# A change to a kernel

A Trainium2 kernel in Tile. Each change is traced through the code before it is run; then its result is given, and at the end why.

## The inputs

From the reference program:

~~~python
kernel_name = 'mk_adaln_attn_ffn_d1_seqx_r4_589c89'
~~~

The reference program's inputs, by name, type and shape:

~~~text
x: float32 [8, 512, 256]
fside_16xSxS_0: float32 [16, 512, 512]
cond_64: float32 [8, 64]
mask_BxS_bk0: bool [8, 512]
L0_cond_g_in: float32 [256]
L0_cond_null_attn_bias: float32 [16]
L0_cond_Wq: float32 [256, 1024]
L0_cond_Wkv: float32 [256, 128]
L0_cond_Wo: float32 [1024, 256]
L0_cond_g_out: float32 [256]
L0_attn_Wq: float32 [256, 256]
L0_attn_bq: float32 [256]
L0_attn_Wdown: float32 [256, 64]
L0_attn_bdown: float32 [64]
L0_attn_Wup: float32 [64, 512]
L0_attn_bup: float32 [512]
L0_attn_Wout: float32 [256, 256]
L0_attn_bout: float32 [256]
L0_cond2_wt: float32 [8, 256]
L0_cond2_wg: float32 [8, 64]
L0_cond2_w_gate: float32 [8, 256, 128]
L0_cond2_w_up: float32 [8, 256, 128]
L0_cond2_w_down: float32 [8, 128, 256]
L0_cond2_sw_gate: float32 [256, 256]
L0_cond2_sw_up: float32 [256, 256]
L0_cond2_sw_down: float32 [256, 256]
L0_ffn_in_proj_w: float32 [768, 256]
L0_ffn_in_proj_b: float32 [768]
L0_ffn_out_proj_w: float32 [256, 256]
L0_ffn_out_proj_b: float32 [256]
L0_ffn_ln1_g: float32 [256]
L0_ffn_ln1_b: float32 [256]
L0_ffn_ln2_g: float32 [256]
L0_ffn_ln2_b: float32 [256]
L0_ffn_w_group: float32 [256, 4]
L0_ffn_b_group: float32 [4]
L0_ffn_w_expert: float32 [4, 256, 2]
L0_ffn_b_expert: float32 [4, 2]
L0_ffn_w1: float32 [8, 256, 512]
L0_ffn_b1: float32 [8, 512]
L0_ffn_w2: float32 [8, 512, 256]
L0_ffn_b2: float32 [8, 256]
~~~

## The kernel

This version passes the check below. Parts that the changes do not touch are left out, as marked.

~~~python
from contextlib import ExitStack
from itertools import chain
import concourse.bass as bass
import concourse.tile as tile
from concourse import mybir
from concourse.masks import make_identity
from concourse._compat import with_exitstack
F32 = mybir.dt.float32
U8 = mybir.dt.uint8
I32 = mybir.dt.int32
AF = mybir.ActivationFunctionType
ALU = mybir.AluOpType
AX = mybir.AxisListType
PSUM = bass.MemoryType.PSUM
P = 128
B, S, D = 8, 512, 256
NT = S // P
KD = D // P
H = 16
DH = 64
HD = 16
E = 8
F = 512
EPS = 1e-5
MASKED = -1.0e30
TILE_BITS = 8
TILE = 1 << TILE_BITS
TILES = (B * S - E) // TILE + E
ROW = 2 * D + 16
GB = 2
TILE1_BITS = 7
TILE1 = 1 << TILE1_BITS
TILES1 = ((2 * GB * S - E) // TILE1 + E + 1) // 2 * 2
# ... lines 34 to 36 left out
def tile_adaln_attn_ffn(ctx: ExitStack, tc: tile.TileContext, a: dict, out: bass.AP):
    nc = tc.nc
    def bc(ap, axis, n):
        v = ap.unsqueeze(axis)
        shape = list(v.shape)
        shape[axis] = n
        return v.to_broadcast(shape)
# ... lines 44 to 48 left out
    def weave(main, side, n):
        for _ in main:
            for _ in range(n):
                next(side, None)
        for _ in side:
# ... lines 54 to 74 left out
        return mv, rs
    def rows_of(vec, n=P):
        return vec.partition_broadcast(n)
    def cols_of(vec):
        return vec.rearrange("(k p) -> p k", p=P)
    mid = ctx.enter_context(tc.tile_pool(name="mid", bufs=1, reuse_waits="tile"))
# ... lines 81 to 97 stand in the diff
    with nc.allow_non_contiguous_dma(reason="narrow rows"):
        nc.sync.dma_start(w_chosen, a["w_route"].rearrange("(k p) n -> p k n", p=P))
    br_bc = mid.tile([P, 12], F32, name="br_bc", tag="br_bc")
    nc.scalar.dma_start(br_bc, rows_of(a["b_route"]))
    before = mid.tile([P, P], F32, name="before", tag="before")
    nc.gpsimd.memset(before, 1.0)
    nc.gpsimd.affine_select(
        out=before, in_=before, pattern=[[1, P]], compare_op=ALU.is_gt, fill=0.0, base=0, channel_multiplier=-1
    )
    every = mid.tile([P, P], F32, name="every", tag="every")
    nc.gpsimd.memset(every, 1.0)
    token_id = mid.tile([P, B, NT], I32, name="token_id", tag="token_id")
    nc.gpsimd.iota(token_id, pattern=[[P, B * NT]], base=0, channel_multiplier=1)
    e_base = mid.tile([P, E], F32, name="e_base", tag="e_base")
# ... lines 112 to 121 stand in the diff
    nc.gpsimd.memset(sofar1, 0.0)
    tile_no = mid.tile([P, max(TILES, TILES1)], F32, name="tile_no", tag="tile_no")
    nc.gpsimd.iota(
        tile_no,
        pattern=[[1, max(TILES, TILES1)]],
        base=0,
        channel_multiplier=0,
        allow_small_or_imprecise_dtypes=True,
# ... lines 130 to 136 stand in the diff
        nc.tensor.matmul(bank, every, total, start=True, stop=True)
        count = small([P, E], "count")
        nc.vector.tensor_copy(count, bank)
        n_i = small([P, E], "n_i", I32)
        nc.vector.tensor_scalar(n_i, count, size - 1.0, None, ALU.add)
        nc.vector.tensor_scalar(n_i, n_i, bits, None, ALU.arith_shift_right)
        n_t = small([P, E], "n_t")
# ... lines 144 to 160 stand in the diff
        nc.vector.tensor_tensor(of_t, is_e, bc(first, 1, n), ALU.mult)
# ... lines 162 to 173 stand in the diff
        return t
    def oh_wload(name, src, cols):
        n = src.shape[0] // P
        return oh_load(name, [P, n, cols], src.rearrange("(k p) n -> p k n", p=P))
    OH_STEPS = 29
    oh_w = {}
    def load_oh():
        with nc.allow_non_contiguous_dma(reason="small vectors by partition"):
# ... lines 182 to 194 left out
        its = list(its)
# ... lines 196 to 204 left out
    oh_done = [0] * B
    def over_heads():
        while oh_todo:
            yield from one_over_heads(*oh_todo.pop(0))
    def one_over_heads(i, b, row=None):
        def bank(shape, name):
            return oh_ps[-1].tile(shape, F32, name=name, tag="m")
        if row is None:
            rows = slice(b * S + i * P, b * S + (i + 1) * P)
            cn = ohp.tile([P, D], F32, name="cn", tag="cn", bufs=2)
            nc.sync.dma_start(cn, cn_d[rows, :])
            xi = ohp.tile([P, D], F32, name="xi", tag="xi", bufs=2)
            nc.sync.dma_start(xi, a["x"][b, i * P : (i + 1) * P, :])
        else:
            cn = row
        yield
        pct = bank([P, KD, P], "pct")
        for k in range(KD):
            nc.tensor.transpose(pct[:, k, :], cn[:, k * P : (k + 1) * P], ident)
        cT = ohp.tile([P, KD, P], F32, name="cT", tag="cT")
# ... lines 225 to 227 left out
        qk = ohp.tile([P, 2, H, HD], F32, name="qk", tag="qk")
        pq = bank([P, D], "pq_h")
# ... lines 230 to 232 left out
        pl = bank([64, P], "pl")
        for k in range(KD):
            nc.tensor.matmul(pl, oh_w["awd"][:, k, :], cT[:, k, :], start=(k == 0), stop=(k == KD - 1))
        lat = ohp.tile([64, P], F32, name="lat", tag="lat")
# ... lines 237 to 250 left out
        at = ohp.tile([P, H, H], F32, name="at", tag="at")
        oh = ohp.tile([P, H, HD], F32, name="oh", tag="oh", bufs=2)
        def products(dst, of):
            prs = {}
            for c in range(11):
                if c < 8:
                    pr = prs[c] = ohp.tile([P, 2, 16, 16], F32, name="pr", tag="prod", bufs=4)
# ... lines 258 to 267 left out
        nc.scalar.activation(at, at, AF.Exp, scale=HD**-0.5)
# ... lines 269 to 279 left out
        ohT = ohp.tile([P, KD, P], F32, name="ohT", tag="ohT")
        nc.scalar.copy(ohT, poT)
        px = bank([P, D], "px")
        for k in range(KD):
            nc.tensor.matmul(px, ohT[:, k, :], oh_w["awout"][:, k, :], start=(k == 0), stop=(k == KD - 1))
        if row is not None:
            pin(nc.vector.tensor_tensor(row, px, oh_w["bout"], ALU.add))
# ... lines 287 to 289 left out
        xo = ohp.tile([P, D], F32, name="xo", tag="xo", bufs=1)
        pin(nc.vector.tensor_tensor(xo, px, xi, ALU.add))
        nc.sync.dma_start(rows_d[rows, 0:D], xo)
        r = b % GB * S + i * P
        nc.sync.dma_start(x1_d[b // GB][r : r + P, :], xo)
# ... lines 295 to 298 left out
    early_keys = aw.tile([1, B, LAST * P], U8, name="early_keys", tag="early_keys")
    nc.sync.dma_start(early_keys, a["mask"][:, 0 : LAST * P].unsqueeze(0))
    kept_i = aw.tile([1, 1], I32, name="kept", tag="kept")
    nc.vector.tensor_reduce(kept_i, early_keys, AX.XY, ALU.max)
# ... lines 303 to 309 left out
    with nc.allow_non_contiguous_dma(reason="small vectors by partition"):
# ... lines 311 to 323 left out
    for k in range(KD):
        for g in range(2):
            pr = ohp.tile([P, 8, DH], F32, name="wn_pr", tag="prod", bufs=4)
            nc.vector.tensor_tensor(
                pr,
                wq[:, k, g * 512 : (g + 1) * 512].rearrange("p (h d) -> p h d", h=8),
                bc(nk_bc, 1, 8),
                ALU.mult,
            )
            nc.vector.tensor_reduce(
                wn[:, k, g].rearrange("p j hh -> p hh j"),
                pr.rearrange("p (hh j) d -> p hh j d", j=2),
                AX.X,
                ALU.add,
            )
    def hand_over(i, b, pc, mv, rs):
        cn = ohp.tile([P, D], F32, name="cn_out", tag="cn", bufs=2)
        nc.vector.tensor_scalar(cn, pc, mv[:, 0, 0:1], rs[:, 0:1], ALU.subtract, ALU.mult)
        nc.sync.dma_start(cn_d[b * S + i * P : b * S + (i + 1) * P, :], cn)
# ... lines 343 to 348 stand in the diff
            bp_ = ph.enter_context(tc.tile_pool(name="a_bias", bufs=5, reuse_waits="tile"))
            wk = ph.enter_context(tc.tile_pool(name="a_wk", bufs=2, reuse_waits="tile"))
            ps_s = ph.enter_context(tc.tile_pool(name="a_ps_s", bufs=2, space=PSUM))
            ps_t = ph.enter_context(tc.tile_pool(name="a_ps_t", bufs=2, space=PSUM))
            ps_o = ph.enter_context(tc.tile_pool(name="a_ps_o", bufs=2, space=PSUM))
            ps_m = ph.enter_context(tc.tile_pool(name="a_ps_m", bufs=2, space=PSUM))
            oh_ps.append(ps_m)
            def wtile(shape, name):
                return wp.tile(shape, F32, name=name, tag=name)
# ... lines 358 to 364 left out
            steps = [(i, bp) for i in range(NT) for bp in range(B // 2)]
# ... lines 366 to 369 left out
            nc.vector.tensor_reduce(sel_j, sela.rearrange("p (h c) -> p c h", h=4), AX.X, ALU.max)
            sel_h = wtile([8, 4], "sel_h")
            nc.vector.tensor_reduce(sel_h, sela.rearrange("p (h c) -> p h c", h=4), AX.X, ALU.max)
            kT = [kvp.tile([65, S], F32, name=f"kT{b}", tag=f"kT{b}") for b in range(B)]
            vs = [kvp.tile([P, NT, DH], F32, name=f"v{b}", tag=f"v{b}") for b in range(B)]
            for b in range(B):
                m8 = ohp.tile([65, S], U8, name="m8", tag="prod", bufs=4)
# ... lines 377 to 387 left out
            def cut_bias(i, gjs):
                for g, j in gjs:
                    d = bias[i, g, j][:, :, i * P :]
                    nc.gpsimd.affine_select(
                        out=d,
                        in_=d,
                        pattern=[[0, 4], [-1, P]],
                        compare_op=ALU.is_ge,
                        fill=MASKED,
                        base=0,
                        channel_multiplier=1,
                    )
            ready = {}
            def prepare(n):
                i, bp = steps[n]
                xp = x_pairs.pop(n)
# ... lines 404 to 406 left out
                for t in range(2):
                    nc.vector.tensor_scalar(
                        xh[:, t, :], xp[:, t, :], mv[:, t, 0:1], rs[:, t : t + 1], ALU.subtract, ALU.mult
# ... lines 410 to 415 left out
                xT = wk.tile([P, KD, 2 * P], F32, name="xT", tag="xT")
# ... lines 417 to 455 left out
            def queries(n, g):
                xT = ready[n][0]
# ... lines 458 to 476 left out
            def open_unit(x):
                n, g, bl = units[x]
# ... lines 479 to 483 left out
            def score(x, j, h):
                n, g, bl = units[x]
# ... lines 486 to 525 left out
            def apply(x, kt):
                n, g, bl = units[x]
# ... lines 528 to 540 left out
            def normalize(x):
                n, g, bl = units[x]
# ... lines 543 to 560 left out
            def divide(x):
                n, g, bl = units[x]
                f = state.pop(x)
                if g == 0:
                    oTs[n, bl] = wk.tile([P, 8, P], F32, name="oT", tag="oT", bufs=3)
# ... lines 566 to 568 left out
            def finish(x):
                n, g, bl = units[x]
# ... lines 571 to 604 left out
            def chores(x):
                n, g, bl = units[x]
                i, bp = steps[n]
                u = 2 * g + bl
                one, k = [], 0
# ... lines 610 to 624 left out
                two = iter(())
                if u == 0:
                    if n + 2 < len(steps):
                        load_x(n + 2)
                    two = queries(n, 1)
                    k += 2
                    if n + 1 < len(steps):
                        two = chain(two, prepare(n + 1))
                        k += 5
                elif u == 1 and n + 1 < len(steps):
                    two = queries(n + 1, 0)
# ... lines 636 to 643 left out
            for x, (n, g, bl) in enumerate(units):
                n_t = 2 * (steps[n][0] + 1)
# ... lines 646 to 687 left out
    def late_keys():
        with ExitStack() as ph:
            wp = ph.enter_context(tc.tile_pool(name="l_w", bufs=1, reuse_waits="tile"))
# ... lines 691 to 694 left out
            ps_m = ph.enter_context(tc.tile_pool(name="l_ps_m", bufs=2, space=PSUM))
            oh_ps.append(ps_m)
            tail = slice(LAST * P, S)
            PAIRS = B // 2
# ... lines 699 to 708 left out
            for g in range(2):
                for j in range(2):
                    nc.sync.dma_start(bias[:, g, j], bias_v[g, j, tail, :, tail])
                    nc.gpsimd.affine_select(
                        out=bias[:, g, j],
                        in_=bias[:, g, j],
                        pattern=[[0, 4], [-1, P]],
                        compare_op=ALU.is_ge,
                        fill=MASKED,
                        base=0,
                        channel_multiplier=1,
# ... lines 720 to 723 left out
            qTs = [
                [[wp.tile([65, 4, 2 * P], F32, name=f"qT{u}{g}{j}", tag=f"qT{u}{g}{j}") for j in range(2)] for g in range(2)]
# ... lines 726 to 733 left out
            pn = ps_m.tile([P, D], F32, name="pn", tag="m")
# ... lines 735 to 739 left out
            row = wp.tile([P, D], F32, name="row", tag="row")
# ... lines 741 to 758 left out
            def prepare(bp):
# ... lines 760 to 770 left out
                xT = wk.tile([P, KD, 2 * P], F32, name="xT", tag="xT")
# ... lines 772 to 832 left out
            def score(x, j):
                bp, g, bl = units[x]
# ... lines 835 to 871 left out
            def quotients(x):
                f = state[x]
                rc = f["rc"]
                nc.vector.tensor_tensor(rc, f["ngm"], f["ns"], ALU.subtract)
# ... lines 876 to 878 left out
                for j in range(2):
                    nc.vector.tensor_tensor(f[j], f[j], bc(rc[:, j, :], 2, P), ALU.mult)
# ... lines 881 to 887 left out
            def apply(x):
                bp, g, bl = units[x]
                f = state.pop(x)
                po = ps_o.tile([P, 4 * P], F32, name="po", tag="o")
                for j in range(2):
                    nc.tensor.matmul(
                        po[j * DH : (j + 1) * DH, :], vs[:, 2 * bp + bl, :], f["pT", j], start=True, stop=True
                    )
                if g == 0:
                    oTs[bp, bl] = wk.tile([P, 8, P], F32, name="oT", tag="oT")
                nc.scalar.copy(oTs[bp, bl][:, 4 * g : 4 * g + 4, :].rearrange("p h q -> p (h q)"), po)
            def finish(x):
                bp, g, bl = units[x]
                if g == 0:
                    return
                oT = oTs.pop((bp, bl))
                pc = ps_m.tile([P, D], F32, name="pc", tag="m")
# ... lines 905 to 908 left out
                hand_over(LAST, 2 * bp + bl, pc, mv, rs)
            side = over_heads_here()
            prep = chain.from_iterable(prepare(bp) for bp in range(PAIRS))
            for _ in range(9):
                next(prep)
            def aside(n):
                for _ in range(n):
# ... lines 916 to 921 stand in the diff
                    aside(2)
                    if 0 < x <= n:
                        turn(x - 1, j)
                    aside(2)
                    if x % 4 < 3:
                        for _ in range((2, 2, 1)[x % 4] if j else (2, 1, 1)[x % 4]):
# ... lines 928 to 936 left out
            for _ in over_heads():
                pass
    kept = nc.values_load(kept_i, min_val=0, max_val=1)
    with tc.If(kept != 0) as arms:
        any_keys()
    assert not oh_todo and sum(oh_done) == NT * B - (B - BESIDE)
    oh_done[:] = [0] * B
    with arms.Else():
        late_keys()
    assert not oh_todo and sum(oh_done) == NT * B - (B - BESIDE)
    shared.close()
    oh_ps.clear()
    oh_todo += [(LAST, b) for b in range(BESIDE, B)]
    def transposed(pool, ps, src, tag, bufs=1, ps_tag="t"):
        dst = pool.tile([P, KD, S], F32, name=tag, tag=tag, bufs=bufs)
        for k in range(KD):
            pt = ps.tile([P, NT, P], F32, name="pt_" + tag, tag=ps_tag)
            for t in range(NT):
                nc.tensor.transpose(pt[:, t, :], src[:, t, k * P : (k + 1) * P], ident)
            copy(k, dst[:, k, :], pt.rearrange("p t q -> p (t q)"))
        return dst
    def first_max(pool, src, rank, tag, oh):
        p, n, w = src.shape
        m = pool.tile([p, n], F32, name="fm_m" + tag, tag="fm_m" + tag)
        nc.vector.tensor_reduce(m, src, AX.X, ALU.max)
        nc.vector.tensor_tensor(oh, src, bc(m, 2, w), ALU.is_equal)
        nc.vector.tensor_tensor(oh, oh, bc(rank, 1, n), ALU.mult)
        r = pool.tile([p, n], F32, name="fm_r" + tag, tag="fm_r" + tag)
        nc.vector.tensor_reduce(r, oh, AX.X, ALU.max)
        nc.vector.tensor_tensor(oh, oh, bc(r, 2, w), ALU.is_equal)
        return m
    def choose(wk, ps, tag, xT):
        pl = ps.tile([P, NT, 12], F32, name="pl_g", tag=tag)
        for t in range(NT):
            for k in range(KD):
                nc.tensor.matmul(
                    pl[:, t, :], xT[:, k, t * P : (t + 1) * P], w_chosen[:, k, :], start=(k == 0), stop=(k == KD - 1)
                )
        gl = wk.tile([P, NT, 4], F32, name="gl", tag="gl", bufs=1)
        nc.vector.tensor_tensor(gl, pl[:, :, 0:4], bc(br_bc[:, 0:4], 1, NT), ALU.add)
        el = wk.tile([P, NT * 4, 2], F32, name="el", tag="el", bufs=1)
        nc.vector.tensor_tensor(
            el.rearrange("p (t g) e -> p t (g e)", t=NT), pl[:, :, 4:12], bc(br_bc[:, 4:12], 1, NT), ALU.add
# ... lines 980 to 1000 left out
    def alone(dma, key, why):
        tc.declare_no_dep(dma.ins, group=key, reason=why)
        tc.add_to_no_dep_group(key, dma.ins)
    def hand_on_to(wk, ps, tag, b, xr):
        xT = transposed(wk, ps, xr[:, :, 0:D], "x2T", ps_tag=tag)
# ... lines 1006 to 1011 left out
        for t in range(NT):
            nc.vector.tensor_tensor(sofar[:, t + 1, :], sofar[:, t, :], oe[:, t, :], ALU.add)
        pr = ps.tile([P, NT, E], F32, name="pr_r", tag=tag)
        nc.tensor.matmul(pr, before, oe, start=True, stop=False)
        nc.tensor.matmul(pr, every, sofar[:, 0:NT, :], start=False, stop=True)
        place = wk.tile([P, NT, E], F32, name="place", tag="place", bufs=1)
        nc.vector.tensor_tensor(place, pr, bc(e_base, 1, NT), ALU.add)
        nc.vector.tensor_tensor(place, place, oe, ALU.mult)
        pf = wk.tile([P, NT], F32, name="pf", tag="pf", bufs=1)
        nc.vector.tensor_reduce(pf, place, AX.X, ALU.add)
        pi = wk.tile([P, NT], I32, name="pi", tag="pi")
        nc.vector.tensor_copy(pi, pf)
        nc.vector.tensor_copy(sofar[:, 0, :], sofar[:, NT, :])
        for t in range(NT):
            sc = nc.gpsimd.indirect_dma_start(
                out=ids_d,
                out_offset=bass.IndirectOffsetOnAxis(ap=pi[:, t : t + 1], axis=0),
                in_=token_id[:, b, t : t + 1],
                in_offset=None,
                bounds_check=E * B * S - 1,
                oob_is_err=False,
            )
            alone(sc, "ids", "no two tokens have one place")
        yield
    with ExitStack() as ph:
        wp = ph.enter_context(tc.tile_pool(name="b_w", bufs=1, reuse_waits="tile"))
        wk = ph.enter_context(tc.tile_pool(name="b_wk", bufs=2, reuse_waits="tile"))
        ps_s = ph.enter_context(tc.tile_pool(name="b_ps_s", bufs=2, space=PSUM))
        ps_o = ph.enter_context(tc.tile_pool(name="b_ps_o", bufs=1, space=PSUM))
        ps_m = ph.enter_context(tc.tile_pool(name="b_ps_m", bufs=3, space=PSUM))
        def load(name, shape, src, eng=None):
            t = wp.tile(shape, F32, name=name, tag=name)
# ... lines 1044 to 1048 left out
        with nc.allow_non_contiguous_dma(reason="small vectors by partition"):
            wtT = wload("wtT", a["wtT"], E)
            wgT = load("wgT", [64, E], a["wgT"], nc.scalar)
            gT = load("gT", [64, B], a["condT"], nc.scalar)
# ... lines 1053 to 1059 left out
        wv = wp.tile([P, KD, H, HD], F32, name="wv", tag="wv")
        bv_bc = wp.tile([P, H, HD], F32, name="bv_bc", tag="bv_bc")
        with nc.allow_non_contiguous_dma(reason="values without their padding"):
# ... lines 1063 to 1068 left out
            )
        wop = wload("wop", a["wo_pad"], D)
        VW = HD + 1
        v_sets = [wp.tile([P, NT, H * VW + 32 - VW], F32, name=f"v{u}", tag=f"v{u}") for u in range(3)]
        for t_ in v_sets:
            nc.gpsimd.memset(t_, 1.0)
# ... lines 1075 to 1089 stand in the diff
            gb = wk.tile([64, P], F32, name="gb", tag="gb", bufs=1)
            nc.vector.tensor_copy(gb, gT[:, b : b + 1].to_broadcast([64, P]))
            pl = ps_m.tile([P, NT, E], F32, name="pl_r", tag="m")
            for t in range(NT):
                for k in range(KD):
                    nc.tensor.matmul(
                        pl[:, t, :], xT[:, k, t * P : (t + 1) * P], wtT[:, k, :], start=(k == 0), stop=False
# ... lines 1097 to 1099 left out
            nc.vector.tensor_reduce(m, pl, AX.X, ALU.max)
            sc = wk.tile([P, NT, E], F32, name="r_sc", tag="r_sc")
            nc.vector.tensor_tensor(sc, pl, bc(m, 2, E), ALU.subtract)
            nc.scalar.activation(sc, sc, AF.Exp, scale=0.5)
            nc.vector.tensor_reduce(m, sc, AX.X, ALU.add)
# ... lines 1105 to 1114 stand in the diff
            m2 = first_max(wk, s2, rank8, "2", oc[:, 1])
            den = wk.tile([P, NT], F32, name="r_den", tag="r_den")
            nc.vector.tensor_tensor(den, m1, m2, ALU.add)
            nc.vector.tensor_scalar(den, den, 1e-20, None, ALU.add)
            nc.vector.reciprocal(den, den)
            nc.vector.tensor_tensor(mw[:, 0], m1, den, ALU.mult)
            nc.vector.tensor_tensor(mw[:, 1], m2, den, ALU.mult)
            both_e = wk.tile([P, NT, E], F32, name="r_o", tag="r_o")
            nc.vector.tensor_tensor(both_e, oc[:, 0], oc[:, 1], ALU.add)
            yield
            sf = sofar1[:, q]
            for t in range(NT):
                nc.vector.tensor_tensor(sf[:, t + 1, :], sf[:, t, :], both_e[:, t, :], ALU.add)
# ... lines 1128 to 1197 stand in the diff
                    for u in range(2):
# ... lines 1199 to 1205 stand in the diff
                    for c in range(2):
                        for k in range(KD):
                            nc.tensor.matmul(
                                pg[:, c, u, :], w[:, u, c, k, :], xT[:, k, u, :], start=(k == 0), stop=(k == KD - 1)
                            )
                hh = hs[j] = wk.tile([P, 2, P], F32, name="hh1", tag="hh1")
                nc.scalar.mul(hh, pg[:, 0], 0.01)
# ... lines 1213 to 1219 stand in the diff
                    nc.tensor.matmul(py[:, u, :], hh[:, u, :], wd[:, u, :], start=True, stop=True)
                y1 = wk.tile([P, 2, D], F32, name="y1", tag="y1")
# ... lines 1222 to 1246 stand in the diff
            narrow(PAIRS - 1)
            yield
        def gated(xT, wg_, wu_):
            pg = ps_m.tile([P, S], F32, name="pg", tag="m")
            for k in range(KD):
                nc.tensor.matmul(pg, wg_[:, k, :], xT[:, k, :], start=(k == 0), stop=(k == KD - 1))
# ... lines 1253 to 1256 left out
            pu = ps_m.tile([P, S], F32, name="pu", tag="m")
            for k in range(KD):
                nc.tensor.matmul(pu, wu_[:, k, :], xT[:, k, :], start=(k == 0), stop=(k == KD - 1))
# ... lines 1260 to 1262 left out
        kone = wp.tile([P, 1], F32, name="kone", tag="kone")
        nc.vector.tensor_reduce(
            kone, selb.rearrange("p (h r) -> p h r", h=4)[:, :, 0], AX.X, ALU.add
        )
        nc.vector.tensor_tensor(bkp, bkp, kone.to_broadcast([P, 4]), ALU.add)
        nmz = [wp.tile([P, NT, P], F32, name=f"nmz{u}", tag=f"nmz{u}") for u in range(2)]
        for t_ in nmz:
            nc.gpsimd.memset(t_, 0.0)
        def hand_on(b, xr):
# ... lines 1272 to 1295 stand in the diff
                hc = yield from gated(xT, swg[:, :, c * P : (c + 1) * P], swu[:, :, c * P : (c + 1) * P])
                hs.append(hc)
            yg = {}
            for u in range(2):
                pd = ps_m.tile([P, 2, D], F32, name="pd", tag="m")
# ... lines 1301 to 1308 left out
            for t in range(NT + 2):
                if t < NT:
                    yg[t] = wk.tile([P, 2, D], F32, name="yg", tag="yg", bufs=3)
                    for c in range(2):
                        nc.gpsimd.indirect_dma_start(
                            out=yg[t][:, c, :],
                            out_offset=None,
                            in_=y1_d[grp],
                            in_offset=bass.IndirectOffsetOnAxis(ap=yi[:, c, t : t + 1], axis=0),
                            bounds_check=TILES1 * TILE1 - 1,
                            oob_is_err=False,
                        )
                if t > 1:
                    for c in range(2):
                        yt = y[:, t - 2, :]
                        pin(
                            nc.vector.scalar_tensor_tensor(
                                yt, yg[t - 2][:, c, :], mw[:, c, t - 2 : t - 1], yt, ALU.mult, ALU.add
# ... lines 1327 to 1330 left out
        def project(n):
# ... lines 1332 to 1334 left out
            pq = ps_m.tile([P, S], F32, name="pq_s", tag="m")
# ... lines 1336 to 1340 left out
            pk = ps_m.tile([P, S], F32, name="pk_s", tag="m")
            for k in range(KD):
                nc.tensor.matmul(pk, wkp[:, k, gs], yT[:, k, :], start=(k == 0), stop=(k == KD - 1))
            kk = ks[n] = wk.tile([P, S], F32, name="k_s", tag="k_s", bufs=3)
            nc.scalar.activation(kk, pk, AF.Identity, bias=bkp[:, g : g + 1])
            yield
# ... lines 1347 to 1353 stand in the diff
            yield
            for u in range(2):
                pv = ps_m.tile([P, 2, D], F32, name="pv_s", tag="m")
                for t in range(2):
                    q = (2 * u + t) * P
# ... lines 1359 to 1372 left out
        def heads(pr):
            return [slice(hd * 32, hd * 32 + 32) for hd in (2 * pr, 2 * pr + 1)]
        def greatest(n, t, pr):
            pss = ps_s.tile([P, 2, S], F32, name="pss", tag="s")
            for u, r in enumerate(heads(pr)):
# ... lines 1378 to 1380 left out
            return lambda: nc.vector.tensor_reduce(
                nmz[n % 2].rearrange("p t (h r) -> p t h r", h=4)[:, t, 2 * pr : 2 * pr + 2, HD],
                pss,
                AX.X,
# ... lines 1385 to 1387 left out
        def augment(n):
            pm = ps_m.tile([P, NT, P], F32, name="pm", tag="m")
# ... lines 1390 to 1393 left out
        def weigh(n, c, pr):
            pst = ps_s.tile([P, 2, S], F32, name="pst", tag="s")
            for u, r in enumerate(heads(pr)):
# ... lines 1397 to 1399 left out
            pT = weights[n, c, pr] = wk.tile([P, 2, S], F32, name="pT_s", tag="pT_s", bufs=3)
            return lambda: nc.scalar.activation(pT, pst, AF.Exp)
        def both(m, t, n, c, pr):
            after = []
            if m < 4 * B:
                after.append(greatest(m, t, pr))
            if n >= 0:
                after.append(weigh(n, c, 1 - pr))
# ... lines 1408 to 1410 left out
        def gather(n, c):
# ... lines 1412 to 1414 left out
            ws = [weights.pop((n, c, pr)) for pr in range(2)]
# ... lines 1416 to 1424 left out
        for t_ in ones_over:
            nc.gpsimd.memset(t_, 0.0)
        def divide(n):
# ... lines 1428 to 1431 left out
            row = lambda t: t.rearrange("(h r) q -> h r q", h=4)[:, HD]
# ... lines 1433 to 1478 left out
        for _ in chain(route(0), route(1), mixture(0), begin(0), project(0), project(1)):
# ... lines 1480 to 1484 left out
        for j in range(8 + LEAD):
            n, i, pr = half(j)
# ... lines 1487 to 1492 left out
        for q in range(B // GB):
            plan.append((64 * q + 16, begin(2 * q + 1), BEGIN))
            if q + 1 < B // GB:
                plan += [(None, route(GB * q + GB + u), ROUTE) for u in range(GB)]
                plan.append((None, mixture(q + 1), MIX))
                plan.append((64 * q + 48, begin(2 * q + 2), BEGIN))
        side, goals, total = [], [], 0
        for by, it, n in plan:
            side.append(it)
            total += n
            if by is not None:
                goals.append((by, total))
# ... lines 1505 to 1507 left out
        for j in range(halves):
            n, i, pr = half(j)
# ... lines 1510 to 1513 left out
            assert pm == pr
            both(m, t, n, i, pr)
            for _ in range(3 + j % 2):
                next(late, None)
            if j % 8 == 8 - LEAD and n + 1 < 4 * B:
                augment(n + 1)
            if j % 8 in (1, 2):
                if j % 8 == 1:
                    after = project(n + 2) if n + 2 < 4 * B else iter(())
# ... lines 1523 to 1528 left out
            while done < due - 1e-6:
                assert next(side, "end") != "end"
                done += 1
            if pr == 0 and i:
# ... lines 1533 to 1537 left out
        assert done == total and next(side, "end") == "end"
        for _ in chain(over, end(B - 1)):
            pass
    with ExitStack() as ph:
        wp = ph.enter_context(tc.tile_pool(name="c_w", bufs=1, reuse_waits="tile"))
        wk = ph.enter_context(tc.tile_pool(name="c_wk", bufs=2, reuse_waits="tile"))
# ... lines 1544 to 1546 left out
        b1c = wp.tile([P, E, 4], F32, name="b1c", tag="b1c")
        with nc.allow_non_contiguous_dma(reason="small vectors by partition"):
            nc.scalar.dma_start(b1c, a["b1"].rearrange("e (c p) -> p e c", p=P))
        g2_bc = wp.tile([P, D], F32, name="g2_bc", tag="g2_bc")
        nc.scalar.dma_start(g2_bc, rows_of(a["ln2_g"]))
        b2_bc = wp.tile([P, D], F32, name="b2_bc", tag="b2_bc")
        nc.scalar.dma_start(b2_bc, rows_of(a["ln2_b"]))
        def small(shape, name, dtype=F32):
            return wp.tile(shape, dtype, name=name, tag=name)
        xgs = [small([P, TILE // P, ROW], f"xg{u}") for u in range(4)]
# ... lines 1557 to 1563 stand in the diff
        def fetch(j):
            e = nc.sync.value_load(steer[0:1, 0, j : j + 1], min_val=0, max_val=E - 1)
            r0 = nc.sync.value_load(steer[0:1, 1, j : j + 1], min_val=0, max_val=places - TILE)
            ids = wk.tile([P, U], I32, name="ids_j", tag="ids_j", bufs=6)
            with nc.allow_non_contiguous_dma(reason="a number for each row"):
                nc.sync.dma_start(ids, ids_d[bass.ds(r0, TILE), :].rearrange("(u p) o -> p (u o)", p=P))
            xg = xgs[j % len(xgs)]
            for u in range(U):
                nc.gpsimd.indirect_dma_start(
                    out=xg[:, u, :],
                    out_offset=None,
                    in_=rows_d,
                    in_offset=bass.IndirectOffsetOnAxis(ap=ids[:, u : u + 1], axis=0),
                    bounds_check=B * S - 1,
                    oob_is_err=False,
                )
            w1 = wk.tile([P, KD, F], F32, name="w1", tag="w1", bufs=3)
            nc.sync.dma_start(w1, a["w1"][bass.ds(e, 1)].rearrange("e (k p) f -> p (e k) f", p=P))
            w2 = wk.tile([P, 4, D], F32, name="w2", tag="w2", bufs=3)
            nc.sync.dma_start(w2, a["w2"][bass.ds(e, 1)].rearrange("e (c p) d -> p (e c) d", p=P))
            b2 = wk.tile([P, D], F32, name="b2", tag="b2", bufs=3)
            nc.sync.dma_start(b2, a["b2"][bass.ds(e, 1), :].rearrange("e d -> (e d)").partition_broadcast(P))
            bsel = wk.tile([P, 4, E], F32, name="bsel", tag="bsel", bufs=3)
            nc.vector.tensor_tensor(
                bsel, b1c.rearrange("p e c -> p c e"), bc(is_e[:, j, :], 1, 4), ALU.mult
            )
            b1 = wk.tile([P, 4], F32, name="b1", tag="b1", bufs=3)
            nc.vector.tensor_reduce(b1, bsel, AX.X, ALU.add)
            tiles[j] = ids, xg, w1, w2, b2, b1
        xTs, hs = {}, {}
        def turn(j):
            xg = tiles[j][1]
            xT = xTs[j] = wk.tile([P, KD, TILE], F32, name="xTj", tag="xTj", bufs=2)
            pt = ps_t.tile([P, KD, U, P], F32, name="pt_j", tag="t")
            for k in range(KD):
                for u in range(U):
                    nc.tensor.transpose(pt[:, k, u, :], xg[:, u, D + k * P : D + (k + 1) * P], ident)
            copy(j, xT.rearrange("p k q -> p (k q)"), pt.rearrange("p k u q -> p (k u q)"))
        def widen(j):
            _, _, w1, _, _, b1 = tiles[j]
            xT = xTs.pop(j)
            h = hs[j] = wk.tile([P, 4, TILE], F32, name="h_e", tag="h_e", bufs=3)
            for c in range(4):
                ph_ = ps_h.tile([P, TILE], F32, name="ph", tag="h")
                for k in range(KD):
                    nc.tensor.matmul(
                        ph_, w1[:, k, c * P : (c + 1) * P], xT[:, k, :], start=(k == 0), stop=(k == KD - 1)
# ... lines 1611 to 1615 left out
        def close(j):
            ids, xg, _, w2, b2, _ = tiles.pop(j)
            h = hs.pop(j)
            py = ps_y.tile([P, U, D], F32, name="py", tag="y")
# ... lines 1620 to 1638 left out
            for u in range(U):
                sc = nc.gpsimd.indirect_dma_start(
                    out=out_f,
                    out_offset=bass.IndirectOffsetOnAxis(ap=ids[:, u : u + 1], axis=0),
                    in_=z[:, u, :],
                    in_offset=None,
                    bounds_check=B * S - 1,
                    oob_is_err=False,
# ... lines 1647 to 1660 left out
def _arrays(i):
# ... lines 1662 to 1731 left out
    sel = np.zeros((2, 4, 4, 2, DH), f32)
# ... lines 1733 to 1754 left out
~~~

## The check

Each version is built for the chip and then run in the instruction-level simulator with its race detector on. The run must end, and the outputs must be finite and agree with the reference within bounds. A version can fail by a data race, a semaphore race, a deadlock, NaN or inf, wrong values, a read of memory that it has not written, or a refusal by the build. The simulator fills memory that was never written with NaN and refuses most reads of bytes that still belong to an earlier tile. Tile gives a tile its slot at its first write; tiles of one tag take their slots in the order in which the code first writes them, while other ready work may be reordered; a deadlock over slots is found when the kernel is built. The race detector takes semaphore waits and drains, with what follows from them, as order. Queue order serves between TensorE's matmuls and transposes, except in the row-tile case below; on another engine it does not order a compute instruction's write after an earlier compute instruction's read, whatever the distance. It also counts as data races, when nothing orders them, two engines on one PSUM bank and 32-partition quadrant, reads included; two matmuls from different row tiles of one tiling mode into one bank and quadrant; and two Pool instructions in which different Q7 cores both read or both write the same 16 partitions, the cores being counted from each operand's start partition. A wait on an engine's compute instruction covers its earlier compute instructions. Most reads of SBUF or PSUM bytes last written under another tensor's name are refused, padding included.

## Change 1, to the kernel above

~~~diff
--- before.py
+++ after.py
@@ -81,17 +81,10 @@
     dram = ctx.enter_context(tc.tile_pool(name="dram", bufs=1, space=bass.MemoryType.DRAM))
     places = E * B * S + TILES * TILE
     ids_d = dram.tile([places, 1], I32, name="ids", tag="ids")
-    none = mid.tile([P, places // P], I32, name="none", tag="none")
-    nc.gpsimd.memset(none, B * S)
-    nc.sync.dma_start(ids_d.rearrange("(p n) o -> p (n o)", p=P), none)
     rows_d = dram.tile([B * S, ROW], F32, name="rows", tag="rows")
-    places1 = E * GB * S + TILES1 * TILE1
-    assert places1 % P == 0
-    ids1_d, x1_d, y1_d = [], [], []
+    xs_d = dram.tile([TILES1 * TILE1, D], F32, name="xs", tag="xs")
+    x1_d, y1_d = [], []
     for q in range(B // GB):
-        t = dram.tile([places1, 1], I32, name=f"ids1{q}", tag=f"ids1{q}")
-        nc.sync.dma_start(t.rearrange("(p n) o -> p (n o)", p=P), none[:, 0 : places1 // P])
-        ids1_d.append(t)
         x1_d.append(dram.tile([GB * S, D], F32, name=f"x1_{q}", tag=f"x1_{q}"))
         y1_d.append(dram.tile([TILES1 * TILE1, D], F32, name=f"y1_{q}", tag=f"y1_{q}"))
     w_chosen = mid.tile([P, KD, 12], F32, name="wr", tag="wr")
@@ -112,10 +105,6 @@
     nc.gpsimd.iota(
         e_base, pattern=[[B * S, E]], base=0, channel_multiplier=0, allow_small_or_imprecise_dtypes=True
     )
-    e_base1 = mid.tile([P, E], F32, name="e_base1", tag="e_base1")
-    nc.gpsimd.iota(
-        e_base1, pattern=[[GB * S, E]], base=0, channel_multiplier=0, allow_small_or_imprecise_dtypes=True
-    )
     sofar = mid.tile([P, NT + 1, E], F32, name="sofar", tag="sofar")
     nc.gpsimd.memset(sofar, 0.0)
     sofar1 = mid.tile([P, B // GB, NT + 1, E], F32, name="sofar1", tag="sofar1")
@@ -130,7 +119,7 @@
     )
     e_no = mid.tile([P, E], F32, name="e_no", tag="e_no")
     nc.gpsimd.iota(e_no, pattern=[[1, E]], base=0, channel_multiplier=0, allow_small_or_imprecise_dtypes=True)
-    def table(pool, bank, total, base, n, bits, name):
+    def table(pool, bank, total, n, bits, name, base=None):
         def small(shape, what, dtype=F32):
             return pool.tile(shape, dtype, name=name + what, tag=name + what, bufs=1)
         size = float(1 << bits)
@@ -144,17 +133,21 @@
         nc.vector.tensor_copy(n_t, n_i)
         end_t = small([P, E], "end_t")
         nc.vector.tensor_tensor_scan(end_t, every[:, 0:E], n_t, 0.0, ALU.mult, ALU.add)
+        lead = small([P, E], "lead")
+        nc.vector.tensor_tensor(lead, end_t, n_t, ALU.subtract)
+        nc.vector.tensor_scalar(lead, lead, size, None, ALU.mult)
         past = small([P, n, E], "past")
         no = tile_no[:, 0:n]
         nc.vector.tensor_tensor(past, bc(end_t, 1, n), bc(no, 2, E), ALU.is_le)
         t_e = small([P, n], "t_e")
         nc.vector.tensor_reduce(t_e, past, AX.X, ALU.add)
         nc.vector.tensor_scalar(t_e, t_e, float(E - 1), None, ALU.min)
+        steer = small([P, 2, n], "steer", I32)
+        nc.vector.tensor_copy(steer[:, 0, :], t_e)
+        if base is None:
+            return steer, None, lead
         is_e = past
         nc.vector.tensor_tensor(is_e, bc(e_no, 1, n), bc(t_e, 2, E), ALU.is_equal)
-        lead = small([P, E], "lead")
-        nc.vector.tensor_tensor(lead, end_t, n_t, ALU.subtract)
-        nc.vector.tensor_scalar(lead, lead, size, None, ALU.mult)
         first = small([P, E], "first")
         nc.vector.tensor_tensor(first, base, lead, ALU.subtract)
         of_t = small([P, n, E], "of_t")
@@ -162,12 +155,17 @@
         t_start = small([P, n], "t_start")
         nc.vector.tensor_reduce(t_start, of_t, AX.X, ALU.add)
         nc.vector.scalar_tensor_tensor(t_start, no, size, t_start, ALU.mult, ALU.add)
-        steer = small([P, 2, n], "steer", I32)
-        nc.vector.tensor_copy(steer[:, 0, :], t_e)
         nc.vector.tensor_copy(steer[:, 1, :], t_start)
-        return steer, is_e, first
+        return steer, is_e, lead
     ohp = ctx.enter_context(tc.tile_pool(name="oh", bufs=1, reuse_waits="tile"))
     cn_d = dram.tile([B * S, D], F32, name="cn", tag="cn")
+    none = ohp.tile([P, places // P], I32, name="none", tag="prod", bufs=4)
+    nc.gpsimd.memset(none, B * S)
+    nc.sync.dma_start(ids_d.rearrange("(p n) o -> p (n o)", p=P), none)
+    def fill():
+        zero = ohp.tile([P, 2 * D], F32, name="zero", tag="prod", bufs=4)
+        nc.gpsimd.memset(zero, 0.0)
+        nc.scalar.dma_start(xs_d.rearrange("(n p u) c -> p n (u c)", p=P, u=2), bc(zero, 1, TILES1 // 2))
     def oh_load(name, shape, src, eng=None):
         t = ohp.tile(shape, F32, name=name, tag=name)
         (eng or nc.sync).dma_start(t, src)
@@ -343,6 +341,7 @@
         if i < LAST or b < BESIDE:
             oh_todo.append((i, b))
     def any_keys():
+        fill()
         with ExitStack() as ph:
             wp = ph.enter_context(tc.tile_pool(name="a_w", bufs=1, reuse_waits="tile"))
             kvp = ph.enter_context(tc.tile_pool(name="a_kv", bufs=1, reuse_waits="tile"))
@@ -916,6 +915,8 @@
                     next(side, None)
             n = len(units)
             for x in range(n + 3):
+                if x == n // 2:
+                    fill()
                 for j in range(2):
                     if x < n:
                         score(x, j)
@@ -1075,15 +1076,13 @@
         bo_bc = load("bo_bc", [P, D], rows_of(a["bo"]), nc.scalar)
         g1_bc = load("g1_bc", [P, D], rows_of(a["ln1_g"]), nc.scalar)
         b1_bc = load("b1_bc", [P, D], rows_of(a["ln1_b"]), nc.scalar)
-        def alone_id(dma, q):
-            alone(dma, f"ids1{q}", "no two tokens have one place")
-        sel = {}
+        chosen, ranks, slots, sel = {}, {}, {}, {}
         def route(b):
             q, bl = divmod(b, GB)
             if b not in x1:
                 load_x1(b)
             yield
-            xT = x1Ts[b] = transposed(wk, ps_m, x1.pop(b), "x1T", bufs=2, ps_tag="m")
+            xT = x1Ts[b] = transposed(wk, ps_m, x1[b], "x1T", bufs=2, ps_tag="m")
             yield
             if (b + 1) % GB:
                 load_x1(b + 1)
@@ -1105,10 +1104,11 @@
             nc.vector.reciprocal(m, m)
             nc.vector.tensor_tensor(sc, sc, bc(m, 2, E), ALU.mult)
             yield
-            oc = wp.tile([P, 2, NT, E], F32, name=f"oc{b}", tag=f"oc{b}")
-            mw = wp.tile([P, 2, NT], F32, name=f"mw{b}", tag=f"mw{b}")
-            pf = wp.tile([P, 2, NT], F32, name=f"pf{b}", tag=f"pf{b}")
-            sel[b] = oc, mw, pf
+            if bl == 0:
+                chosen[q] = wp.tile([P, GB, 2, NT, E], F32, name="oc", tag="oc", bufs=2)
+                ranks[q] = wp.tile([P, GB, NT, E], F32, name="rk", tag="rk", bufs=2)
+            oc = chosen[q][:, bl]
+            mw = sel[b] = wp.tile([P, 2, NT], F32, name=f"mw{b}", tag=f"mw{b}")
             m1 = first_max(wk, sc, rank8, "1", oc[:, 0])
             s2 = wk.tile([P, NT, E], F32, name="r_s2", tag="r_s2")
             nc.vector.scalar_tensor_tensor(s2, oc[:, 0], -2.0, sc, ALU.mult, ALU.add)
@@ -1128,70 +1128,61 @@
             pr = ps_m.tile([P, NT, E], F32, name="pr_1", tag="m")
             nc.tensor.matmul(pr, before, both_e, start=True, stop=False)
             nc.tensor.matmul(pr, every, sf[:, 0:NT, :], start=False, stop=True)
-            place = wk.tile([P, NT, E], F32, name="place1", tag="place1")
-            nc.vector.tensor_tensor(place, pr, bc(e_base1, 1, NT), ALU.add)
-            at = wk.tile([P, 2, NT, E], F32, name="place2", tag="place2")
-            nc.vector.tensor_tensor(at, oc, bc(place, 1, 2), ALU.mult)
-            nc.vector.tensor_reduce(pf.rearrange("p c t -> p (c t)"), at.rearrange("p c t e -> p (c t) e"), AX.X, ALU.add)
-            pi = wk.tile([P, 2, NT], I32, name="pi1", tag="pi1")
-            nc.vector.tensor_copy(pi, pf)
+            nc.vector.tensor_copy(ranks[q][:, bl], pr)
             nc.vector.tensor_copy(sf[:, 0, :], sf[:, NT, :])
-            for c in range(2):
-                for t in range(NT):
-                    sc_ = nc.gpsimd.indirect_dma_start(
-                        out=ids1_d[q],
-                        out_offset=bass.IndirectOffsetOnAxis(ap=pi[:, c, t : t + 1], axis=0),
-                        in_=token_id[:, bl, t : t + 1],
-                        in_offset=None,
-                        bounds_check=E * GB * S - 1,
-                        oob_is_err=False,
-                    )
-                    alone_id(sc_, q)
-            yield
-        xg1 = [wp.tile([P, 2, D], F32, name=f"xg1{u}", tag=f"xg1{u}") for u in range(3)]
-        for t_ in xg1:
-            nc.gpsimd.memset(t_, 0.0)
-        shift = {}
+            yield
         PAIRS = TILES1 // 2
-        WAIT = 4
+        WAIT = 5
         def mixture(q):
             bank = ps_m.tile([P, E], F32, name="pn1", tag="m")
-            steer, _, first = table(wp, bank, sofar1[:, q, 0, :], e_base1, TILES1, TILE1_BITS, "m_")
-            shift[q] = wp.tile([P, E], F32, name="shift", tag="shift", bufs=2)
-            nc.vector.tensor_scalar(shift[q], first, -1.0, None, ALU.mult)
-            yield
-            yield
+            steer, _, lead = table(wp, bank, sofar1[:, q, 0, :], TILES1, TILE1_BITS, "m_")
+            rk, oc = ranks.pop(q), chosen.pop(q)
+            nc.vector.tensor_tensor(
+                rk.rearrange("p b t e -> p (b t) e"), rk.rearrange("p b t e -> p (b t) e"), bc(lead, 1, GB * NT), ALU.add
+            )
+            nc.vector.tensor_tensor(
+                oc.rearrange("p b c t e -> p b c (t e)"),
+                oc.rearrange("p b c t e -> p b c (t e)"),
+                bc(rk.rearrange("p b t e -> p b (t e)"), 2, 2),
+                ALU.mult,
+            )
+            sf_ = wk.tile([P, GB * 2 * NT], F32, name="slot_f", tag="slot_f", bufs=1)
+            nc.vector.tensor_reduce(sf_, oc.rearrange("p b c t e -> p (b c t) e"), AX.X, ALU.add)
+            slot = slots[q] = wp.tile([P, GB, 2, NT], I32, name="slot", tag="slot", bufs=2)
+            nc.vector.tensor_copy(slot.rearrange("p b c t -> p (b c t)"), sf_)
             got, xTs, hs = {}, {}, {}
+            def scatter(bl):
+                xb = x1.pop(GB * q + bl)
+                for c in range(2):
+                    for t in range(NT):
+                        sc_ = nc.gpsimd.indirect_dma_start(
+                            out=xs_d,
+                            out_offset=bass.IndirectOffsetOnAxis(ap=slot[:, bl, c, t : t + 1], axis=0),
+                            in_=xb[:, t, :],
+                            in_offset=None,
+                            bounds_check=TILES1 * TILE1 - 1,
+                            oob_is_err=False,
+                        )
+                        alone(sc_, f"xs{q}", "no two tokens have one place")
             def fetch(j):
-                ids_j = []
                 w = wk.tile([P, 2, 2, KD, P], F32, name="w_gu", tag="w_gu")
                 wd = wk.tile([P, 2, D], F32, name="w_dn", tag="w_dn", bufs=3)
                 for u in range(2):
                     i = 2 * j + u
                     e = nc.sync.value_load(steer[0:1, 0, i : i + 1], min_val=0, max_val=E - 1)
-                    r0 = nc.sync.value_load(steer[0:1, 1, i : i + 1], min_val=0, max_val=places1 - TILE1)
-                    ids = wk.tile([P, 1], I32, name="ids1_j", tag="ids1_j", bufs=8)
-                    with nc.allow_non_contiguous_dma(reason="a number for each row"):
-                        nc.sync.dma_start(ids, ids1_d[q][bass.ds(r0, TILE1), :])
-                    ids_j.append(ids)
                     for c, src in enumerate(("w_gate", "w_up")):
                         nc.sync.dma_start(
                             w[:, u, c], a[src][bass.ds(e, 1)].rearrange("e (k p) m -> p (e k) m", p=P)
                         )
                     nc.sync.dma_start(wd[:, u], a["w_down"][bass.ds(e, 1)].rearrange("e m d -> (e m) d"))
-                got[j] = ids_j, w, wd
+                got[j] = w, wd
+            rows_of_pair = {}
             def rows(j):
-                for u in range(2):
-                    nc.gpsimd.indirect_dma_start(
-                        out=xg1[j % len(xg1)][:, u, :],
-                        out_offset=None,
-                        in_=x1_d[q],
-                        in_offset=bass.IndirectOffsetOnAxis(ap=got[j][0][u], axis=0),
-                        bounds_check=GB * S - 1,
-                        oob_is_err=False,
-                    )
+                xg = rows_of_pair[j] = wk.tile([P, 2, D], F32, name="xg1", tag="xg1")
+                r = 2 * j * TILE1
+                nc.sync.dma_start(xg, xs_d[r : r + 2 * TILE1, :].rearrange("(u p) c -> p u c", p=P))
             def turn(j):
-                xg = xg1[j % len(xg1)]
+                xg = rows_of_pair.pop(j)
                 xT = xTs[j] = wk.tile([P, KD, 2, P], F32, name="xT1", tag="xT1")
                 pt = ps_m.tile([P, KD, 2, P], F32, name="pt_1", tag="m")
                 for k in range(KD):
@@ -1199,7 +1190,7 @@
                         nc.tensor.transpose(pt[:, k, u, :], xg[:, u, k * P : (k + 1) * P], ident)
                 nc.scalar.copy(xT.rearrange("p k u q -> p (k u q)"), pt.rearrange("p k u q -> p (k u q)"))
             def widen(j):
-                w = got[j][1]
+                w = got[j][0]
                 xT = xTs.pop(j)
                 pg = ps_m.tile([P, 2, 2, P], F32, name="pg1", tag="m")
                 for u in range(2):
@@ -1213,7 +1204,7 @@
                 pin(nc.vector.tensor_tensor(hh, hh, pg[:, 0], ALU.max))
                 pin(nc.vector.tensor_tensor(hh, hh, pg[:, 1], ALU.mult))
             def narrow(j):
-                wd = got.pop(j)[2]
+                wd = got.pop(j)[1]
                 hh = hs.pop(j)
                 py = ps_m.tile([P, 2, D], F32, name="py1", tag="m")
                 for u in range(2):
@@ -1222,25 +1213,27 @@
                 nc.scalar.copy(y1, py)
                 r = 2 * j * TILE1
                 nc.scalar.dma_start(y1_d[q][r : r + 2 * TILE1, :].rearrange("(u p) c -> p u c", p=P), y1)
+            scatter(0)
             fetch(0)
             yield
+            scatter(1)
+            fetch(1)
+            for _ in range(WAIT - 1):
+                yield
             rows(0)
-            fetch(1)
-            yield
             rows(1)
-            for _ in range(WAIT - 2):
-                yield
+            yield
+            yield
             turn(0)
             yield
             for j in range(PAIRS):
                 widen(j)
                 if j + 2 < PAIRS:
+                    rows(j + 2)
                     fetch(j + 2)
                 yield
                 if j:
                     narrow(j - 1)
-                if j + 2 < PAIRS:
-                    rows(j + 2)
                 if j + 1 < PAIRS:
                     turn(j + 1)
                 yield
@@ -1272,24 +1265,13 @@
             yield from hand_on_to(wk, ps_m, "m", b, xr)
         x1, x1Ts = {}, {}
         def load_x1(b):
-            x1[b] = wk.tile([P, NT, D], F32, name="x1", tag="x1", bufs=1)
+            x1[b] = wk.tile([P, NT, D], F32, name="x1", tag="x1", bufs=2)
             r = b % GB * S
             assert oh_done[b] == NT
             nc.sync.dma_start(x1[b], x1_d[b // GB][r : r + S, :].rearrange("(t p) c -> p t c", p=P))
         def experts(b, y):
             grp = b // GB
-            oc, mw, pf = sel.pop(b)
-            at = wk.tile([P, 2, NT, E], F32, name="place2", tag="place2")
-            nc.vector.tensor_tensor(
-                at.rearrange("p c t e -> p (c t) e"),
-                oc.rearrange("p c t e -> p (c t) e"),
-                bc(shift[grp], 1, 2 * NT),
-                ALU.mult,
-            )
-            yp = wk.tile([P, 2 * NT], F32, name="yp", tag="yp")
-            nc.vector.tensor_reduce(yp, at.rearrange("p c t e -> p (c t) e"), AX.X, ALU.add)
-            yi = wk.tile([P, 2, NT], I32, name="yi", tag="yi")
-            nc.vector.tensor_tensor(yi.rearrange("p c t -> p (c t)"), yp, pf.rearrange("p c t -> p (c t)"), ALU.add)
+            mw, yi = sel.pop(b), slots[grp][:, b % GB]
             xT = x1Ts.pop(b)
             hs = []
             for c in range(2):
@@ -1347,7 +1329,7 @@
         def begin(b):
             y = ys[b] = wk.tile([P, NT, D], F32, name="y", tag="y", bufs=3)
             yield from experts(b, y)
-            if b + 1 < B:
+            if b + 1 < B and (b + 1) % GB == 0:
                 load_x1(b + 1)
             yT = yTs[b] = transposed(wk, ps_m, y, "yT", bufs=2, ps_tag="m")
             nc.gpsimd.tensor_tensor(y, y, bc(bo_bc, 1, NT), ALU.add)
@@ -1557,7 +1539,7 @@
         for t in xgs:
             nc.gpsimd.memset(t, 0.0)
         pn = ps_t.tile([P, E], F32, name="pn", tag="t")
-        steer, is_e, _ = table(wp, pn, sofar[:, 0, :], e_base, TILES, TILE_BITS, "")
+        steer, is_e, _ = table(wp, pn, sofar[:, 0, :], TILES, TILE_BITS, "", e_base)
         U = TILE // P
         out_f = out.rearrange("b s c -> (b s) c")
         tiles = {}
~~~

### Trace

1. Hunks in order.
- DRAM set-up: `none` leaves `mid`; `ids1_d` and `places1` go; one `xs_d` of [TILES1*TILE1, D] arrives, shared by all four groups.
- `e_base1` goes.
- `table`: `base` becomes last and optional, `lead` is computed earlier, an early return is added, and the third result is now `lead`.
- `ohp`: `none` and `zero` take tag "prod"; `fill()` zeroes `xs_d`.
- `any_keys` and `late_keys` each call `fill()`.
- `route`: `x1[b]` is kept; `chosen` and `ranks` are per-group tiles; the id scatter is gone.
- `mixture`: slots computed, `scatter(bl)` writes x rows to `xs_d`, `rows` is a plain DMA, `WAIT` is 5, the order of steps changes.
- `widen` and `narrow`: indices into `got`.
- `load_x1` has bufs=2; `experts` uses `slots`; `begin` loads only at group starts.
- Phase c calls `table` with `e_base` last.

2. Sizes. TILES = 4088//256 + 8 = 23. `places` = 32768 + 5888 = 38656, and /128 = 302 ints = 1208 bytes. TILES1 = (15+8+1)//2*2 = 24, so `xs_d` has 3072 rows and PAIRS = 12. Tag "prod" holds [P,2,16,16] F32 = 2048 bytes; `zero` [P,512] is 2048 and `none` 1208. Neither enlarges the slot.

3. Does `fill` cover every row? "(n p u) c -> p n (u c)" with p=128, u=2 gives n=12. Row = 256n + 2p + u: first 0, middle (n=6, p=0) 1536, last 11*256+254+1 = 3071. The source is `bc(zero, 1, 12)`, [P,12,512], a repeated source, which the Trainium skill's DMA page allows; the destination names each element once. It is issued from ACT, F32 to F32, so no cast. Each arm of the If calls it, so whichever arm runs, `xs_d` is written in full.

4. Can `zero` jam tag "prod" in `late_keys`? It is first written at `x == n // 2`, when `over_heads` may be suspended with products alive (`bufs=4`; part of `products` is left out). `zero` depends on a memset and one DMA only. If all four slots are held, the oldest product is freed by a reader that does not need `zero`, and the scheduler may place that reader first. The next `pr` then waits for a slot that either the DMA of `zero` or the reader of another product frees, and neither needs that `pr`. No cycle follows from the printed lines. In `any_keys` the call comes before any head work; the four `wn_pr` tiles already have their reductions in front.

5. `table`. For the groups the call is (wp, bank, total, 24, 7, "m_"), base None. `steer[:, 0, :]` is written before `return steer, None, lead`; `steer[:, 1, :]` stays unwritten. Is it read? The new `fetch` has only `value_load(steer[0:1, 0, i : i + 1])`, and the `r0` load is deleted. Phase c passes `e_base` as the seventh argument, matching the signature, and gets row 1 from `t_start`.

6. Slot arithmetic. Old row of y1: pf - (base - lead), with pf = base + rank, giving lead + rank. New: `rk + lead`, multiplied by the one-hot `oc` and summed over e. Same number. Shapes: rk as [P,8,8] against `bc(lead,1,8)`; oc as [P,2,2,32] against rk [P,2,1→2,32]; the reduction takes [P,16,8] to [P,16]. Example: counts 130 and 5 give tiles 2 and 1, leads 0 and 256; tile 2 is row 256, expert 1. At most 23 tiles are used, so slots stay below 3072, and lead + rank is unique per choice.

7. Stale rows. Group 0's unused rows are zero; later groups see old x rows there, finite. Their y1 rows are never indexed by `slots`. Neither NaN nor wrong values follow.

8. Step counts, since `assert done == total` binds them to a left-out MIX. Old mixture: 2 + 1 + 1 + (WAIT-2) + 1 + 24 + 1 = WAIT + 28 = 32. New: 1 + (WAIT-1) + 2 + 1 + 24 + 1 = WAIT + 28 = 33. The form in WAIT is identical, so a MIX written with WAIT holds; the definition is left out and a literal 32 would break the build. Route loses one `yield` and gains one.

9. `x1` lifetime. Group 0: route(0) loads 0 and then 1, two slots. mixture(0) pops 0 and 1 in `scatter`. begin(0): (0+1)%2 = 1, no load. begin(1): loads 2 into a slot whose scatter is earlier in the code. route(2) finds 2 and loads 3; mixture(1) pops both. begin(3), begin(5) load 4, 6; begin(7) stops at `b + 1 < B`. Does `experts` need `x1[b]`? In the passing code route had already popped it, and `experts` works from `x1Ts.pop(b)`, so a left-out use of `x1[0]` would have failed already.

10. Ordering on `xs_d`. Scatters in one group are exempt from each other by `alone(sc_, f"xs{q}", ...)`. `rows(0)` is outside the group and therefore waits for all sixteen. The next group's first scatter must wait for the twelve reads of `rows`. Could the second scatter lose that wait to the group? If it is issued from the same Pool queue behind the first, the first's wait has already held the issuing sequencer; the DMA page says semaphore waits sit there before dispatch. Writes of group 0 are ordered before those of group 1 through these reads. The distinct key per q keeps groups from exempting one another.

11. Rings in `mixture`. `xg1` has bufs 2: rows(0), rows(1); turn(0) reads 0; at j=0 rows(2) takes that slot; at j=5 rows(7) follows turn(5); at j=9 rows(11) is last. `w_dn` has bufs=3: fetch(j+2) comes before narrow(j-1), needing the slot that narrow(j-1) frees. That matmul needs `hh`, from widen(j-1), and `wd`, fetched earlier; nothing behind the blocked DMA on sync feeds it. rows(j+2) now stands ahead of the fetch, and turn(j+1) reads rows(j+1), earlier again. No cycle.

12. Other tiles. `chosen` and `ranks` are created at bl==0, consumed in mixture(q), bufs=2. `slots[q]` is last read in begin(2q+1), before mixture(q+1), bufs=2. `got` is now (w, wd), read as [0] and [1]. `tensor_copy(ranks[q][:, bl], pr)` is VectorE reading PSUM into SBUF, legal. The scatter has an int32 offset per partition and F32 rows of 1 KiB in SBUF.

13. Space in phase b: x1 +4096, xg1 -2048, oc -1024, rk +512, pf -256, slot +128, place1/place2 -768, `m_of_t` -768, `none` -1208. The sum is negative, so there is no growth.

14. Weighing. No certain fault appears. The riskiest new access is the reuse of the single `xs_d` by successive groups: the tracked dependence from `rows` to the next group's first scatter, with the per-q key, closes it. What remains is the left-out MIX and the builder's treatment of `zero` amid live products. The forecast is a pass.

Verdict before the run: it passes the check (chance of passing: 82 in 100).

### Result

The version passed the check. It also gave the right result on a Trainium2 chip.

## Why change 1 passed

A near version deadlocked:

~~~text
DeadlockException: Deadlock detected!
Tile x1_13368 (needed by I-13369, InstDMACopy from kernel.py::1271) is waiting for a slot of tag 'x1' (without tag= or offset=, a tile's tag is its name) of pool 'b_wk' (bufs=1); all of that tag's slots are held by x1_13353.
Tile cn_15052 (needed by I-15053, InstDMACopy from kernel.py::213) is waiting for a slot of tag 'cn' (without tag= or offset=, a tile's tag is its name) of pool 'oh' (bufs=2); all of that tag's slots are held by cn_14394, cn_14684.
[cut]
~~~

From that version to this one:

~~~diff
--- before.py
+++ after.py
@@ -1266,5 +1266,5 @@
         x1, x1Ts = {}, {}
         def load_x1(b):
-            x1[b] = wk.tile([P, NT, D], F32, name="x1", tag="x1", bufs=1)
+            x1[b] = wk.tile([P, NT, D], F32, name="x1", tag="x1", bufs=2)
             r = b % GB * S
             assert oh_done[b] == NT
~~~

The change makes `x1[b]` outlive `route`. The transpose now reads `x1[b]` where it used to read `x1.pop(b)`, and `x1.pop(GB * q + bl)` moves into `scatter`.

For group 0, `route(0)` loads `x1[0]` and then calls `load_x1(b + 1)`. `route(1)` must transpose `x1[1]` before it can fill its part of `ranks` and `chosen`. `mixture(0)` computes `slot` from both parts, and only then does `scatter(0)` read `x1[0]` for the last time. So both tiles must be live together, and `bufs=2` gives exactly that.

With `bufs=1`, `x1[1]` waits for a slot that only `scatter(0)` frees, while that scatter waits for results from `x1[1]`. The message shows an `x1` tile needing the single slot of `b_wk`, held by another `x1` tile; it does not print the batch numbers, so the pair is likely 0 and 1. The `cn` line, from the head work, is likely a consequence, since `bufs` of `x1` is the only difference. The rule is from the message and the stated slot behaviour: a tile gets its slot at first write, in code order within a tag.

Across groups, `begin` loads only when `(b + 1) % GB == 0`, after the earlier group's scatters. The old kernel could use one slot because `route` popped each tile at its transpose.

The trace in hindsight. The forecast was right. Step 9 decided it: it runs the loads and pops with "two slots" and finds room at every load. It does not spell out the cycle that a single slot would cause, and step 14 ranks `xs_d` as riskier.

The recount agrees: 23 tiles, 3072 rows, 16 scatters per group, and 32 against 33 steps.

Step 8 rested on the left-out `MIX`; the pass settles that it matches the generator. Step 4 rested partly on left-out lines of `products`; the pass settles that `zero` causes no deadlock there in the build. For step 10, the simulator reports no race on `xs_d`, and the chip run gave the right result.

To carry over. When a change moves the last read of a rotating tile to a later stage that needs results from the next tile of the same tag, count how many must be live at once and compare that with `bufs`.
